# A change to a kernel

A Trainium2 kernel in Tile for eight cores. Each change is traced through the code before it is run; then its result is given, and at the end why.

## The inputs

From the reference program:

~~~python
kernel_name = 'mk_early_fusion_d1_tok_img1024_r4_2694e1'
~~~

The reference program's inputs, by name, type and shape, before any split over the cores:

~~~text
x: bfloat16 [8, 128, 128, 3]
txt: bfloat16 [8, 128, 256]
L0_tok_W: bfloat16 [768, 256]
L0_attn_Wq: bfloat16 [256, 256]
L0_attn_gq: bfloat16 [256]
L0_attn_bq: bfloat16 [256]
L0_attn_Wk: bfloat16 [256, 256]
L0_attn_gk: bfloat16 [256]
L0_attn_bk: bfloat16 [256]
L0_attn_Wv: bfloat16 [256, 256]
L0_attn_gv: bfloat16 [256]
L0_attn_bv: bfloat16 [256]
L0_attn_Wp: bfloat16 [256, 256]
L0_attn_bp: bfloat16 [256]
L0_ffn_W_fc: bfloat16 [1024, 256]
L0_ffn_ln_w: bfloat16 [1024]
L0_ffn_ln_b: bfloat16 [1024]
L0_ffn_W_proj: bfloat16 [256, 1024]
~~~

## The kernel

This version passes the check below.

~~~python
import contextlib
from concourse import mybir, masks
from concourse.replica_groups import (
    PhysicalAddress,
    get_dma_mask_from_physical,
    logical_to_physical_core_id,
)
BF = mybir.dt.bfloat16
F32 = mybir.dt.float32
ALU = mybir.AluOpType
ACT = mybir.ActivationFunctionType
AX = mybir.AxisListType
ET = mybir.EngineType
B = ("core_a", "core_b", "hbm")
NH = 1024
P = 96
def input_shard_spec():
    return {
        "x": (B, None, None, None),
        "txt": (B, None, None),
        "L0_ffn_W_fc": (B, None),
        "L0_ffn_W_proj": (None, B),
        "L0_ffn_ln_w": (B,),
        "L0_ffn_ln_b": (B,),
    }
def rank_address(arm, r):
    phys = logical_to_physical_core_id(arm.logical - arm.logical % 8 + r, arm.node_id_4)
    return PhysicalAddress.from_phys(phys, node_id=arm.node_id_4)
def kernel(tc, ins, outs):
    nc = tc.nc
    out = outs[0]
    V, S, G, T, SP = nc.vector, nc.scalar, nc.gpsimd, nc.tensor, nc.sync
    with contextlib.ExitStack() as es:
        sb = es.enter_context(tc.sbuf_pool(name="sb", bufs=1))
        tp = es.enter_context(tc.psum_pool(name="tp", bufs=2))
        mm = es.enter_context(tc.psum_pool(name="mm", bufs=2))
        big = es.enter_context(tc.psum_pool(name="big", bufs=3))
        st = es.enter_context(tc.psum_pool(name="st", bufs=1))
        es.enter_context(tc.manual_schedule(engines={ET.PE, ET.Activation, ET.DVE, ET.Pool, ET.SP}))
        x_sb = sb.tile([128, 512], BF, name="x_sb")
        wt = sb.tile([112, 8, 256], BF, name="wt")
        hA = sb.tile([P, 256], BF, name="hA")
        hB = sb.tile([P, 256], BF, name="hB")
        wn = sb.tile([128, 4, 2, 256], BF, name="wn")
        wfc = sb.tile([128, 256], BF, name="wfc")
        wpj = sb.tile([128, 2, 128], BF, name="wpj")
        vl = sb.tile([32, 128], BF, name="vl")
        vb = sb.tile([32, 128], BF, name="vb")
        bp = sb.tile([P, 256], BF, name="bp")
        junk = sb.tile([128, 256], BF, name="junk")
        eps = sb.tile([128, 1], F32, name="eps")
        V.memset(junk[:], 0.0)
        V.memset(eps[:], 1e-5)
        scr = sb.tile([128, 1], F32, name="scr")
        S.activation(scr[:], eps[:], ACT.Sqrt)
        V.memset(x_sb[:, 0:64], 0.0)
        V.memset(x_sb[:, 448:512], 0.0)
        V.memset(wt[0:16], 0.0)
        V.memset(vl[:], 0.0)
        V.memset(vb[:], 0.0)
        SP.dma_start(out=x_sb[:, 64:448], in_=ins["x"][0].rearrange("p w c -> p (w c)"))
        SP.dma_start(out=wt[16:112], in_=ins["L0_tok_W"].rearrange("(g p) h -> p g h", g=8))
        SP.dma_start(out=hB[:], in_=ins["txt"][0, 32:128])
        SP.dma_start(out=hA[64:96], in_=ins["txt"][0, 0:32])
        SP.dma_start(out=wfc[:], in_=ins["L0_ffn_W_fc"][:, :])
        SP.dma_start(out=wpj[:], in_=ins["L0_ffn_W_proj"].rearrange("(k p) h -> p k h", p=128))
        for i, n in enumerate("qkv"):
            SP.dma_start(out=wn[:, i], in_=ins["L0_attn_W" + n].rearrange("(k p) d -> p k d", p=128))
        for i, n in enumerate(("ffn_ln_w", "ffn_ln_b")):
            SP.dma_start(out=vl[i:i + 1], in_=ins["L0_" + n].rearrange("(k p) -> k p", p=128))
        for i, n in enumerate(("gq", "gk", "gv", "bq", "bk", "bv")):
            SP.dma_start(out=vb[2 * i:2 * i + 2], in_=ins["L0_attn_" + n].rearrange("(k p) -> k p", p=128))
        SP.dma_start(out=wn[:, 3], in_=ins["L0_attn_Wp"].rearrange("(k p) d -> p k d", p=128))
        SP.dma_start(out=bp[:], in_=ins["L0_attn_bp"].rearrange("(o d) -> o d", o=1).broadcast_to([P, 256]))
        ident = sb.tile([128, 128], BF, name="ident")
        masks.make_identity(nc, ident[:])
        stt = st.tile([128, 512], F32, name="st")
        def warm(n):
            for _ in range(n):
                T.matmul(stt[:, 256:512], junk[:, 0:128], junk[:], start=True, stop=True)
        perm = sb.tile([128, 2, 8, 8], BF, name="perm")
        V.tensor_copy(perm[:], ident[:].rearrange("p (i g t) -> p t g i", g=8, t=2))
        xT = sb.tile([128, 9 * 64], BF, name="xT")
        V.memset(xT[:, 512:576], 0.0)
        ones_f = sb.tile([128, 128], F32, name="ones_f")
        V.memset(ones_f[:], 1.0)
        ones_b = sb.tile([128, 1], BF, name="ones_b")
        V.memset(ones_b[:], 1.0)
        flo = sb.tile([128, 1], F32, name="flo")
        V.memset(flo[:], 0.5e-6 / 8)
        mhalf = sb.tile([128, 6], F32, name="mhalf")
        V.memset(mhalf[:], -0.5)
        gs = sb.tile([128, 8, 2], F32, name="gs")
        bs = sb.tile([128, 8, 12], F32, name="bs")
        wg = sb.tile([128, 8, 518], BF, name="wg")
        fg = [sb.tile([P, 7, 256], BF, name="fg%d" % c) for c in range(2)]
        cc_es = contextlib.ExitStack()
        cc = cc_es.enter_context(tc.collective(
            replica_groups=[list(range(8))],
            shared_outs=[gs[:], bs[:], wg[:], fg[0][:], fg[1][:]], sems=6))
        g = sb.tile([128, 8, 2, P + 1], BF, name="g")
        G.memset(g[:, :, :, P:P + 1], 1.0)
        qT = sb.tile([128, 518], BF, name="qT")
        G.memset(qT[:, 512:518], 1.0)
        bmask = sb.tile([128, 2, 128], BF, name="bmask")
        G.memset(bmask[:], 0.25)
        bm3 = bmask[:].rearrange("p a (j e) -> p a j e", e=16)
        G.affine_select(out=bm3, in_=bm3, pattern=[[0, 2], [-16, 8], [0, 16]], compare_op=ALU.is_ge, fill=0.0,
                        base=0, channel_multiplier=1)
        G.affine_select(out=bm3, in_=bm3, pattern=[[0, 2], [16, 8], [0, 16]], compare_op=ALU.is_ge, fill=0.0,
                        base=15, channel_multiplier=-1)
        xnT = sb.tile([128, 2, 2 * P], BF, name="xnT")
        s6 = sb.tile([P, 4, 6], F32, name="s6")
        mv = sb.tile([P, 4, 2], F32, name="mv")
        rs = sb.tile([P, 4], F32, name="rs")
        sd = sb.tile([P, 4], F32, name="sd")
        xn = sb.tile([P, 4, 256], BF, name="xn")
        def ln_scale(i):
            V.bn_aggr(mv[:, i], s6[:, i])
            S.activation(sd[:, i:i + 1], mv[:, i, 1:2], ACT.Sqrt, bias=eps[:P])
            V.reciprocal(rs[:, i:i + 1], sd[:, i:i + 1])
        def ln_apply(src, i):
            V.tensor_scalar(xn[:, i], src, mv[:, i, 0:1], rs[:, i:i + 1], op0=ALU.subtract, op1=ALU.mult)
        def ln_T(p, i):
            for k in range(2):
                T.transpose(p[:, k], xn[:, i, k * 128:(k + 1) * 128], ident[:P, :P])
        warm(9)
        for t in range(2):
            p = tp.tile([128, 8, 64], F32, name="tp")
            pv = p[:].rearrange("c g (i j) -> c g i j", j=8)
            for j in range(8):
                c0 = 64 + 48 * j - (16, 64)[t]
                T.matmul(pv[:, :, :, j], x_sb[:, c0:c0 + 128], perm[:, t], start=True, stop=True)
            sl = slice(64 * t, 64 * t + 64)
            for h in range(2):
                (V.tensor_copy if t == 0 else S.copy)(
                    xT[sl, 256 * h:256 * h + 256], p[sl, 4 * h:4 * h + 4].rearrange("c g k -> c (g k)"))
        warm(3)
        hp = mm.tile([P, 256], F32, name="mm")
        for gi in range(8):
            T.matmul(hp[:], xT[0:112, gi * 64:gi * 64 + P], wt[:, gi], start=(gi == 0), stop=(gi == 7))
        V.bn_stats(s6[:, 1], hB[:])
        ln_scale(1)
        ln_apply(hB[:], 1)
        V.bn_stats(s6[64:96, 0], hA[64:96])
        pB = mm.tile([128, 2, P], BF, name="mm")
        ln_T(pB, 1)
        gl = sb.tile([128, 2], F32, name="gl")
        ab = sb.tile([128, 256], BF, name="ab")
        S.activation(ab[:], wfc[:], ACT.Abs, accum_out=gl[:, 0:1])
        S.activation(ab[:], wpj[:].rearrange("p k h -> p (k h)"), ACT.Abs, accum_out=gl[:, 1:2])
        cc.remote_dma_broadcast_einops(gs[:], gl[:], remote_sem=cc.sems[0], repeat="R p f -> S p R f")
        cc.wait_inc(cc.sems[0], 16, acquire=[gs[:]])
        wT = sb.tile([128, 4, 2, 256], BF, name="wT")
        def w_T(w, pool, name, copy):
            p = pool.tile([128, 2, 256], BF, name=name)
            for k in range(2):
                for eb in range(2):
                    T.transpose(p[:, k, eb * 128:(eb + 1) * 128],
                                wn[:, w, eb, k * 128:(k + 1) * 128], ident[:])
            return lambda: copy(wT[:, w], p[:])
        ev_q = w_T(0, tp, "tp", S.copy)
        ev_k = w_T(1, tp, "tp", S.copy)
        ev_v = w_T(2, big, "big", V.tensor_copy)
        qkv = [None] * 3
        for w in (2, 0, 1):
            qkv[w] = big.tile([128, 2, 2 * P], F32, name="big")
        bst = sb.tile([128, 4, 6], F32, name="bst")
        bl = sb.tile([128, 12], F32, name="bl")
        def qkv_mm(w, eb, c):
            for k in range(2):
                T.matmul(qkv[w][:, eb, c * P:(c + 1) * P], wT[:, w, k, eb * 128:(eb + 1) * 128],
                         xnT[:, k, c * P:(c + 1) * P], start=(k == 0), stop=(k == 1))
        def qkv_st(j):
            V.bn_stats(bst[:, j], qkv[j // 2][:, j % 2])
        V.bn_stats(s6[0:64, 0], hp[0:64])
        V.bn_aggr(mv[:, 0], s6[:, 0])
        S.activation(sd[:, 0:1], mv[:, 0, 1:2], ACT.Sqrt, bias=eps[:P])
        S.copy(hA[0:64], hp[0:64])
        ev_q()
        ev_k()
        V.tensor_copy(xnT[:, :, P:2 * P], pB[:])
        V.reciprocal(rs[:, 0:1], sd[:, 0:1])
        ln_apply(hA[:], 0)
        ev_v()
        pA = mm.tile([128, 2, P], BF, name="mm")
        ln_T(pA, 0)
        V.tensor_copy(xnT[:, :, 0:P], pA[:])
        for w, c in ((0, 1), (2, 1), (0, 0), (2, 0), (1, 1), (1, 0)):
            for eb in range(2):
                qkv_mm(w, eb, c)
        T.matmul(stt[:, 0:16], ones_f[:], gs[:].rearrange("p r f -> p (r f)"), start=True, stop=True)
        sq = sb.tile([128, 4, 2 * P], BF, name="sq")
        for eb in range(2):
            S.activation(sq[:, 2 * eb], qkv[2][:, eb], ACT.Identity, scale=1.0 / 96, accum_out=bl[:, 4 + eb:5 + eb])
            S.activation(sq[:, 2 * eb + 1], qkv[2][:, eb], ACT.Square, scale=96.0 ** -0.5,
                         accum_out=bl[:, 10 + eb:11 + eb])
        th = sb.tile([128, 2, 8], F32, name="th")
        tpos = sb.tile([128, 2], F32, name="tpos")
        for i in range(2):
            S.activation(th[:, i], stt[:, 0:16].rearrange("p (r f) -> p f r", f=2)[:, i], ACT.Identity,
                         scale=0.5 / (256 * NH), bias=flo[:], accum_out=tpos[:, i:i + 1])
        for j in range(4):
            qkv_st(j)
        bview = bst[:].rearrange("p j (h t) -> p t (j h)", t=3)
        e2 = sb.tile([128, 8], F32, name="e2")
        V.tensor_mul(e2[:], bview[:, 1], bview[:, 1])
        V.tensor_reduce(bl[:, 0:4], bview[:, 1].rearrange("p (j q) -> p j q", q=2), axis=AX.X, op=ALU.add)
        V.scalar_tensor_tensor(e2[:], bview[:, 2], 1.0 / 96, e2[:], op0=ALU.mult, op1=ALU.add)
        V.tensor_reduce(bl[:, 6:10], e2[:].rearrange("p (j q) -> p j q", q=2), axis=AX.X, op=ALU.add)
        cc.remote_dma_broadcast_einops(bs[:], bl[:], remote_sem=cc.sems[1], repeat="R p f -> S p R f")
        cc.wait_inc(cc.sems[1], 16, acquire=[bs[:]])
        vp = tp.tile([128, 2, 32], BF, name="tp")
        T.transpose(vp[:, 0], vl[:], ident[:32, :32])
        T.transpose(vp[:, 1], vb[:], ident[:32, :32])
        ev_p = w_T(3, tp, "tp", S.copy)
        py = [mm.tile([P, 256], F32, name="mm") for _ in range(2)]
        for c, h in enumerate((hA, hB)):
            T.matmul(py[c][:], ident[:P, :P], h[:], start=True, stop=False)
            T.matmul(py[c][:], ident[:P, :P], bp[:], start=False, stop=False)
        lnv = sb.tile([128, 1], F32, name="lnv")
        lnvb = sb.tile([128, 2], BF, name="lnvb")
        gm = sb.tile([128, 2, 6], F32, name="gm")
        b4 = sb.tile([128, 6], F32, name="b4")
        S.mul(lnv[:], vp[:, 0, 0:1], NH ** 0.5)
        S.mul(lnvb[:, 0:1], vp[:, 0, 0:1], NH ** 0.5)
        S.copy(lnvb[:, 1:2], vp[:, 0, 1:2])
        S.activation(b4[:], vp[:, 1, 6:12], ACT.Copy, scale=4.0, bias=-4.0)
        S.mul(gm[:, 0], vp[:, 1, 0:6], 4.0 * 16 ** 0.5)
        ev_p()
        S.activation(scr[:], eps[:], ACT.Sigmoid)
        qn = sb.tile([128, 2, 256], BF, name="qn")
        qb = sb.tile([128, 2, 256], BF, name="qb")
        ws = (wfc[:], wpj[:].rearrange("p k h -> p (k h)"))
        def q_lo(i):
            V.tensor_scalar(qb[:, i], ws[i], -1.0, tpos[:, i:i + 1], op0=ALU.mult, op1=ALU.is_gt)
        def q_hi(i):
            V.scalar_tensor_tensor(qn[:, i], ws[i], tpos[:, i:i + 1], qb[:, i], op0=ALU.is_gt, op1=ALU.subtract)
        q_lo(0)
        q_hi(0)
        q_lo(1)
        warm(7)
        qp = [tp.tile([128, 2, 128], BF, name="tp") for _ in range(2)]
        def q_T(i):
            for k in range(2):
                T.transpose(qp[i][:, k], qn[:, i, k * 128:(k + 1) * 128], ident[:])
        bsum = sb.tile([128, 2, 6], F32, name="bsum")
        for i in range(2):
            V.tensor_reduce(bsum[:, i], bs[:, :, 6 * i:6 * i + 6].rearrange("p r b -> p b r"), axis=AX.X, op=ALU.add)
        bv = sb.tile([128, 6], F32, name="bv")
        V.scalar_tensor_tensor(bv[:], bsum[:, 0], 1.0 / 16, bsum[:, 0], op0=ALU.mult, op1=ALU.mult)
        V.tensor_sub(bv[:], bsum[:, 1], bv[:])
        V.tensor_scalar(bv[:], bv[:], 0.0, 16e-5, op0=ALU.max, op1=ALU.add)
        V.scalar_tensor_tensor(gm[:, 1], bsum[:, 0], 1.0 / 16, gm[:, 0], op0=ALU.mult, op1=ALU.mult)
        br = sb.tile([128, 6], F32, name="br")
        for js in (slice(4, 6), slice(0, 4)):
            G.tensor_tensor(br[:, js], bv[:, js], mhalf[:, js], op=ALU.pow)
        q_hi(1)
        qpT = sb.tile([128, 256], BF, name="qpT")
        q_T(0)
        V.tensor_copy(qT[:, 0:256], qp[0][:].rearrange("p a b -> p (a b)"))
        warm(4)
        q_T(1)
        qps = qp[1][:].rearrange("p a b -> p (a b)")
        warm(3)
        sc = sb.tile([128, 2, 6], F32, name="sc")
        bi = sb.tile([128, 6], F32, name="bi")
        def coef_s(js, n):
            V.tensor_mul(sc[:, :, js], gm[:, :, js], br[:, js].unsqueeze(1).broadcast_to([128, 2, n]))
        def coef_b(js):
            V.tensor_sub(bi[:, js], b4[:, js], sc[:, 1, js])
        coef_s(slice(4, 6), 2)
        V.tensor_copy(qpT[:], qps)
        coef_b(slice(4, 6))
        V.tensor_scalar(qT[:, 256:512], qps, lnv[:], None, op0=ALU.mult)
        pub = tp.tile([128, 4], F32, name="tp")
        for k in range(2):
            T.matmul(pub[:, 2 * k:2 * k + 2], qpT[:, k * 128:(k + 1) * 128], lnvb[:], start=True, stop=True)
        V.tensor_copy(qT[:, 513:517], pub[:])
        warm(4)
        cc.remote_dma_broadcast_einops(wg[:], qT[:], remote_sem=cc.sems[2], repeat="R p f -> S p R f")
        cc.wait_inc(cc.sems[2], 16, acquire=[wg[:]])
        coef_s(slice(0, 4), 4)
        coef_b(slice(0, 4))
        vT = sb.tile([128, 2, 2 * P], BF, name="vT")
        qs = sb.tile([128, 2, 2 * P], BF, name="qs")
        ks = sb.tile([128, 2, 2 * P], BF, name="ks")
        vs = sb.tile([P, 2, 2, 128], BF, name="vs")
        vv = sb.tile([128, 2, 128], BF, name="vv")
        M = sb.tile([128, 2, 256], BF, name="M")
        qk = sb.tile([128, 2, 2 * P], BF, name="qk")
        def sig(d, w, eb):
            j = 2 * w + eb
            S.activation(d[:, eb], qkv[w][:, eb], ACT.Sigmoid, bias=bi[:, j:j + 1], scale=sc[:, 0, j:j + 1])
        pt = [tp.tile([P, 2, 128], BF, name="tp") for _ in range(2)]
        pm = []
        for eb in range(2):
            sig(vT, 2, eb)
            for c in range(2):
                T.transpose(pt[eb][:, c], vT[:, eb, c * P:(c + 1) * P], ident[:])
            V.tensor_copy(vs[:, eb], pt[eb][:])
            warm(1)
        for eb in range(2):
            sig(qs, 0, eb)
            sig(ks, 1, eb)
        pvv = (stt[:, 0:128], big.tile([128, 128], F32, name="big")[:])
        for eb in range(2):
            for c in range(2):
                T.matmul(pvv[eb], vs[:, eb, c], vs[:, eb, c], start=(c == 0), stop=(c == 1))
            V.tensor_mul(vv[:, eb], pvv[eb], bmask[:, eb])
        V.tensor_mul(qk[:, 0], qs[:, 0], ks[:, 0])
        for eb in range(2):
            pm.append(tp.tile([128, 256], F32, name="tp"))
            T.matmul(pm[eb][:], vv[:, eb], wT[:, 3, eb], start=True, stop=True)
        V.tensor_copy(M[:, 0], pm[0][:])
        V.tensor_mul(qk[:, 1], qs[:, 1], ks[:, 1])
        V.tensor_copy(M[:, 1], pm[1][:])
        for eb in range(2):
            for c in range(2):
                T.matmul(py[c][:], qk[:, eb, c * P:(c + 1) * P], M[:, eb], start=False, stop=(eb == 1))
        S.activation(scr[:], eps[:], ACT.Sqrt)
        x2T = sb.tile([128, 2, 2 * P], BF, name="x2T")
        ubf = sb.tile([128, 4], F32, name="ubf")
        ubc = sb.tile([128, 4], BF, name="ubc")
        V.bn_stats(s6[:, 2], py[0][:])
        V.bn_aggr(mv[:, 2], s6[:, 2])
        S.activation(sd[:, 2:3], mv[:, 2, 1:2], ACT.Sqrt, bias=eps[:P])
        V.bn_stats(s6[:, 3], py[1][:])
        V.reciprocal(rs[:, 2:3], sd[:, 2:3])
        V.bn_aggr(mv[:, 3], s6[:, 3])
        S.activation(sd[:, 3:4], mv[:, 3, 1:2], ACT.Sqrt, bias=eps[:P])
        S.activation(scr[:], eps[:], ACT.Gelu)
        warm(7)
        ln_apply(py[0][:], 2)
        V.reciprocal(rs[:, 3:4], sd[:, 3:4])
        V.tensor_reduce(ubf[:], wg[:, :, 513:517].rearrange("p r f -> p f r"), axis=AX.X, op=ALU.add)
        G.tensor_copy(ubc[:], ubf[:])
        p2 = [tp.tile([128, 2, P], BF, name="tp") for _ in range(2)]
        ln_T(p2[0], 2)
        V.tensor_copy(x2T[:, :, 0:P], p2[0][:])
        ln_apply(py[1][:], 3)
        junk2 = sb.tile([P, P], BF, name="junk2")
        s2 = sb.tile([P, 2], F32, name="s2")
        pg = []
        pu = stt[:].rearrange("p (f a b) -> p f a b", f=2, b=128)
        def rows():
            for f in range(2):
                for k in range(2):
                    T.matmul(pu[:, f, k], ubc[:, 2 * k + f:2 * k + f + 1].broadcast_to([128, 128]), ident[:],
                             start=True, stop=True)
        def ffn1(c, j4):
            cs = slice(c * P, (c + 1) * P)
            if True:
                pf = big.tile([128, 4, P], F32, name="big")
                for i in range(4):
                    for k in range(2):
                        T.matmul(pf[:, i], wg[:, 4 * j4 + i, k * 128:(k + 1) * 128], x2T[:, k, cs],
                                 start=(k == 0), stop=(k == 1))
                js = slice(4 * j4, 4 * j4 + 4)
                S.activation(g[:, js, c, 0:P], pf[:], ACT.Gelu)
        ss = []
        def ffn_stats(c):
            ss.append(big.tile([P, P + 1], F32, name="big"))
            for j in range(8):
                T.matmul(ss[c][:], g[:, j, c, 0:P], g[:, j, c], start=(j == 0), stop=(j == 7))
        def ffn2(c, js):
            if js[0] == 0:
                pg.append(tp.tile([P, 256], F32, name="tp"))
            for j in js:
                T.matmul(pg[c][:], g[:, j, c, 0:P], wg[:, j, 256:512], start=(j == 0), stop=(j == 7))
        rm = sb.tile([P, 1], F32, name="rm")
        f1 = sb.tile([P, 2, 256], F32, name="f1")
        mg = sb.tile([P, 2], F32, name="mg")
        vg = sb.tile([P, 2], F32, name="vg")
        rg = sb.tile([P, 2], F32, name="rg")
        f2 = [sb.tile([P, 256], BF, name="f2%d" % c) for c in range(2)]
        def ffn_var(c):
            c1 = slice(c, c + 1)
            s1 = ss[c][:, P:P + 1]
            V.tensor_scalar(mg[:, c1], s1, -1.0 / NH, None, op0=ALU.mult)
            V.scalar_tensor_tensor(junk2[:], ss[c][:, 0:P], NH * 1e-5, ident[:P, :P], op0=ALU.add, op1=ALU.mult,
                                   accum_out=s2[:, c1])
            V.tensor_scalar(vg[:, c1], s1, mg[:, c1], None, op0=ALU.mult)
            V.tensor_scalar(vg[:, c1], s2[:, c1], vg[:, c1], NH * 1e-5, op0=ALU.add, op1=ALU.max)
            G.tensor_tensor(rg[:, c1], vg[:, c1], mhalf[:P, c1], op=ALU.pow)
        def send(c):
            o = out[:, c * P:(c + 1) * P, :].rearrange("r p f -> p r f")
            for arm in tc.SwitchCoreId([ET.Pool, ET.SP], n=128):
                me = arm.logical % 8
                to = rank_address(arm, 0)
                if me:
                    mask = get_dma_mask_from_physical(arm.pa.phys, to.phys)
                    cc.remote_dma(fg[c][:, me - 1], f2[c][:], remote_sem=cc.sems[3 + c], pid=to.pnc,
                                  routing_id=to.rid, dma_engine_mask=mask,
                                  local_sem=None if c else cc.sems[5])
                    if c:
                        cc.wait_inc(cc.sems[5], bin(mask).count("1"), acquire_for_writing=[f2[0][:]],
                                    block_collective=True)
                else:
                    n = sum(bin(get_dma_mask_from_physical(rank_address(arm, r).phys, to.phys)).count("1")
                            for r in range(1, 8))
                    SP.dma_start(out=o[:, 0], in_=f2[c][:])
                    cc.wait_inc(cc.sems[3 + c], n, acquire=[fg[c][:]])
                    SP.dma_start(out=o[:, 1:8], in_=fg[c][:])
        ub = sb.tile([128, 512], BF, name="ub")
        hb = sb.tile([P, 2, 256], F32, name="hb")
        rows()
        ffn1(0, 0)
        V.tensor_copy(ub[:], stt[:])
        ln_T(p2[1], 3)
        V.tensor_copy(x2T[:, :, P:2 * P], p2[1][:])
        for c in range(2):
            V.tensor_add(hb[:, c], py[c][:], ub[:P, 256:512])
        ffn1(0, 1)
        ffn1(1, 0)
        ffn1(1, 1)
        ffn_stats(0)
        ffn2(0, range(2))
        ffn_stats(1)
        ffn2(0, range(2, 8))
        ffn2(1, range(8))
        ffn_var(0)
        ffn_var(1)
        V.scalar_tensor_tensor(f1[:, 0], ub[:P, 0:256], mg[:, 0:1], pg[0][:], op0=ALU.mult, op1=ALU.add)
        V.tensor_mul(rm[:], rg[:, 1:2], mg[:, 1:2])
        V.scalar_tensor_tensor(f2[0][:], f1[:, 0], rg[:, 0:1], hb[:, 0], op0=ALU.mult, op1=ALU.add)
        send(0)
        V.scalar_tensor_tensor(f1[:, 1], ub[:P, 0:256], rm[:], hb[:, 1], op0=ALU.mult, op1=ALU.add)
        V.scalar_tensor_tensor(f2[1][:], pg[1][:], rg[:, 1:2], f1[:, 1], op0=ALU.mult, op1=ALU.add)
        send(1)
        cc_es.close()
~~~

## The check

Each version is built for the chip and then run in the instruction-level simulator with its race detector on. The run must end, and the outputs must be finite and agree with the reference within bounds. A version can fail by a data race, a semaphore race, a deadlock, NaN or inf, wrong values, a read of memory that it has not written, or a refusal by the build. The simulator fills memory that was never written with NaN and refuses most reads of bytes that still belong to an earlier tile. Tile gives a tile its slot at its first write; tiles of one tag take their slots in the order in which the code first writes them, while other ready work may be reordered; a deadlock over slots is found when the kernel is built.

## Change 1, to the kernel above

~~~diff
--- before.py
+++ after.py
@@ -91,13 +91,14 @@
         mhalf = sb.tile([128, 6], F32, name="mhalf")
         V.memset(mhalf[:], -0.5)
         gs = sb.tile([128, 8, 2], F32, name="gs")
-        bs = sb.tile([128, 8, 12], F32, name="bs")
+        bsv = sb.tile([128, 8, 4], F32, name="bsv")
+        bs = sb.tile([128, 8, 8], F32, name="bs")
         wg = sb.tile([128, 8, 518], BF, name="wg")
         fg = [sb.tile([P, 7, 256], BF, name="fg%d" % c) for c in range(2)]
         cc_es = contextlib.ExitStack()
         cc = cc_es.enter_context(tc.collective(
             replica_groups=[list(range(8))],
-            shared_outs=[gs[:], bs[:], wg[:], fg[0][:], fg[1][:]], sems=6))
+            shared_outs=[gs[:], bsv[:], bs[:], wg[:], fg[0][:], fg[1][:]], sems=7))
         g = sb.tile([128, 8, 2, P + 1], BF, name="g")
         G.memset(g[:, :, :, P:P + 1], 1.0)
         qT = sb.tile([128, 518], BF, name="qT")
@@ -166,7 +167,8 @@
         for w in (2, 0, 1):
             qkv[w] = big.tile([128, 2, 2 * P], F32, name="big")
         bst = sb.tile([128, 4, 6], F32, name="bst")
-        bl = sb.tile([128, 12], F32, name="bl")
+        bl = sb.tile([128, 8], F32, name="bl")
+        blv = sb.tile([128, 4], F32, name="blv")
         def qkv_mm(w, eb, c):
             for k in range(2):
                 T.matmul(qkv[w][:, eb, c * P:(c + 1) * P], wT[:, w, k, eb * 128:(eb + 1) * 128],
@@ -178,28 +180,40 @@
         S.activation(sd[:, 0:1], mv[:, 0, 1:2], ACT.Sqrt, bias=eps[:P])
         S.copy(hA[0:64], hp[0:64])
         ev_q()
-        ev_k()
         V.tensor_copy(xnT[:, :, P:2 * P], pB[:])
         V.reciprocal(rs[:, 0:1], sd[:, 0:1])
         ln_apply(hA[:], 0)
         ev_v()
         pA = mm.tile([128, 2, P], BF, name="mm")
+        T.matmul(stt[:, 0:16], ones_f[:], gs[:].rearrange("p r f -> p (r f)"), start=True, stop=True)
         ln_T(pA, 0)
         V.tensor_copy(xnT[:, :, 0:P], pA[:])
-        for w, c in ((0, 1), (2, 1), (0, 0), (2, 0), (1, 1), (1, 0)):
-            for eb in range(2):
-                qkv_mm(w, eb, c)
-        T.matmul(stt[:, 0:16], ones_f[:], gs[:].rearrange("p r f -> p (r f)"), start=True, stop=True)
-        sq = sb.tile([128, 4, 2 * P], BF, name="sq")
-        for eb in range(2):
-            S.activation(sq[:, 2 * eb], qkv[2][:, eb], ACT.Identity, scale=1.0 / 96, accum_out=bl[:, 4 + eb:5 + eb])
-            S.activation(sq[:, 2 * eb + 1], qkv[2][:, eb], ACT.Square, scale=96.0 ** -0.5,
-                         accum_out=bl[:, 10 + eb:11 + eb])
         th = sb.tile([128, 2, 8], F32, name="th")
         tpos = sb.tile([128, 2], F32, name="tpos")
         for i in range(2):
             S.activation(th[:, i], stt[:, 0:16].rearrange("p (r f) -> p f r", f=2)[:, i], ACT.Identity,
                          scale=0.5 / (256 * NH), bias=flo[:], accum_out=tpos[:, i:i + 1])
+        ev_k()
+        for w, c in ((2, 1), (0, 1), (2, 0), (0, 0), (1, 1), (1, 0)):
+            for eb in range(2):
+                qkv_mm(w, eb, c)
+        qn = sb.tile([128, 2, 256], BF, name="qn")
+        qb = sb.tile([128, 2, 256], BF, name="qb")
+        ws = (wfc[:], wpj[:].rearrange("p k h -> p (k h)"))
+        def q_lo(i):
+            V.tensor_scalar(qb[:, i], ws[i], -1.0, tpos[:, i:i + 1], op0=ALU.mult, op1=ALU.is_gt)
+        def q_hi(i):
+            V.scalar_tensor_tensor(qn[:, i], ws[i], tpos[:, i:i + 1], qb[:, i], op0=ALU.is_gt, op1=ALU.subtract)
+        q_lo(0)
+        q_lo(1)
+        q_hi(0)
+        sq = sb.tile([128, 4, 2 * P], BF, name="sq")
+        for eb in range(2):
+            S.activation(sq[:, 2 * eb], qkv[2][:, eb], ACT.Identity, scale=1.0 / 96, accum_out=blv[:, eb:eb + 1])
+            S.activation(sq[:, 2 * eb + 1], qkv[2][:, eb], ACT.Square, scale=96.0 ** -0.5,
+                         accum_out=blv[:, 2 + eb:3 + eb])
+        cc.remote_dma_broadcast_einops(bsv[:], blv[:], remote_sem=cc.sems[6], repeat="R p f -> S p R f")
+        cc.wait_inc(cc.sems[6], 16, acquire=[bsv[:]])
         for j in range(4):
             qkv_st(j)
         bview = bst[:].rearrange("p j (h t) -> p t (j h)", t=3)
@@ -207,9 +221,10 @@
         V.tensor_mul(e2[:], bview[:, 1], bview[:, 1])
         V.tensor_reduce(bl[:, 0:4], bview[:, 1].rearrange("p (j q) -> p j q", q=2), axis=AX.X, op=ALU.add)
         V.scalar_tensor_tensor(e2[:], bview[:, 2], 1.0 / 96, e2[:], op0=ALU.mult, op1=ALU.add)
-        V.tensor_reduce(bl[:, 6:10], e2[:].rearrange("p (j q) -> p j q", q=2), axis=AX.X, op=ALU.add)
+        V.tensor_reduce(bl[:, 4:8], e2[:].rearrange("p (j q) -> p j q", q=2), axis=AX.X, op=ALU.add)
         cc.remote_dma_broadcast_einops(bs[:], bl[:], remote_sem=cc.sems[1], repeat="R p f -> S p R f")
         cc.wait_inc(cc.sems[1], 16, acquire=[bs[:]])
+        q_hi(1)
         vp = tp.tile([128, 2, 32], BF, name="tp")
         T.transpose(vp[:, 0], vl[:], ident[:32, :32])
         T.transpose(vp[:, 1], vb[:], ident[:32, :32])
@@ -229,59 +244,66 @@
         S.mul(gm[:, 0], vp[:, 1, 0:6], 4.0 * 16 ** 0.5)
         ev_p()
         S.activation(scr[:], eps[:], ACT.Sigmoid)
-        qn = sb.tile([128, 2, 256], BF, name="qn")
-        qb = sb.tile([128, 2, 256], BF, name="qb")
-        ws = (wfc[:], wpj[:].rearrange("p k h -> p (k h)"))
-        def q_lo(i):
-            V.tensor_scalar(qb[:, i], ws[i], -1.0, tpos[:, i:i + 1], op0=ALU.mult, op1=ALU.is_gt)
-        def q_hi(i):
-            V.scalar_tensor_tensor(qn[:, i], ws[i], tpos[:, i:i + 1], qb[:, i], op0=ALU.is_gt, op1=ALU.subtract)
-        q_lo(0)
-        q_hi(0)
-        q_lo(1)
-        warm(7)
         qp = [tp.tile([128, 2, 128], BF, name="tp") for _ in range(2)]
         def q_T(i):
             for k in range(2):
                 T.transpose(qp[i][:, k], qn[:, i, k * 128:(k + 1) * 128], ident[:])
         bsum = sb.tile([128, 2, 6], F32, name="bsum")
-        for i in range(2):
-            V.tensor_reduce(bsum[:, i], bs[:, :, 6 * i:6 * i + 6].rearrange("p r b -> p b r"), axis=AX.X, op=ALU.add)
         bv = sb.tile([128, 6], F32, name="bv")
-        V.scalar_tensor_tensor(bv[:], bsum[:, 0], 1.0 / 16, bsum[:, 0], op0=ALU.mult, op1=ALU.mult)
-        V.tensor_sub(bv[:], bsum[:, 1], bv[:])
-        V.tensor_scalar(bv[:], bv[:], 0.0, 16e-5, op0=ALU.max, op1=ALU.add)
-        V.scalar_tensor_tensor(gm[:, 1], bsum[:, 0], 1.0 / 16, gm[:, 0], op0=ALU.mult, op1=ALU.mult)
         br = sb.tile([128, 6], F32, name="br")
-        for js in (slice(4, 6), slice(0, 4)):
-            G.tensor_tensor(br[:, js], bv[:, js], mhalf[:, js], op=ALU.pow)
-        q_hi(1)
-        qpT = sb.tile([128, 256], BF, name="qpT")
-        q_T(0)
-        V.tensor_copy(qT[:, 0:256], qp[0][:].rearrange("p a b -> p (a b)"))
-        warm(4)
-        q_T(1)
-        qps = qp[1][:].rearrange("p a b -> p (a b)")
-        warm(3)
         sc = sb.tile([128, 2, 6], F32, name="sc")
         bi = sb.tile([128, 6], F32, name="bi")
-        def coef_s(js, n):
+        v_, qk_ = slice(4, 6), slice(0, 4)
+        def var(js, step):
+            if step == 0:
+                V.scalar_tensor_tensor(bv[:, js], bsum[:, 0, js], 1.0 / 16, bsum[:, 0, js], op0=ALU.mult, op1=ALU.mult)
+            elif step == 1:
+                V.tensor_sub(bv[:, js], bsum[:, 1, js], bv[:, js])
+            else:
+                V.tensor_scalar(bv[:, js], bv[:, js], 0.0, 16e-5, op0=ALU.max, op1=ALU.add)
+        def bpow(js):
+            G.tensor_tensor(br[:, js], bv[:, js], mhalf[:, 0:2], op=ALU.pow)
+        def gmean(js):
+            V.scalar_tensor_tensor(gm[:, 1, js], bsum[:, 0, js], 1.0 / 16, gm[:, 0, js], op0=ALU.mult, op1=ALU.mult)
+        def coef_s(js, n=2):
             V.tensor_mul(sc[:, :, js], gm[:, :, js], br[:, js].unsqueeze(1).broadcast_to([128, 2, n]))
         def coef_b(js):
             V.tensor_sub(bi[:, js], b4[:, js], sc[:, 1, js])
-        coef_s(slice(4, 6), 2)
+        qpT = sb.tile([128, 256], BF, name="qpT")
+        pub = tp.tile([128, 4], F32, name="tp")
+        qps = qp[1][:].rearrange("p a b -> p (a b)")
+        q_T(0)
+        S.copy(qT[:, 0:256], qp[0][:].rearrange("p a b -> p (a b)"))
+        warm(8)
+        q_T(1)
+        warm(3)
+        V.tensor_reduce(bsum[:, :, v_], bsv[:].rearrange("p r (a b) -> p a b r", b=2), axis=AX.X, op=ALU.add)
+        for step in range(3):
+            var(v_, step)
+        bpow(v_)
+        gmean(v_)
+        for i in range(2):
+            V.tensor_reduce(bsum[:, i, qk_], bs[:, :, 4 * i:4 * i + 4].rearrange("p r b -> p b r"), axis=AX.X,
+                            op=ALU.add)
+        var(qk_, 0)
         V.tensor_copy(qpT[:], qps)
-        coef_b(slice(4, 6))
-        V.tensor_scalar(qT[:, 256:512], qps, lnv[:], None, op0=ALU.mult)
-        pub = tp.tile([128, 4], F32, name="tp")
+        var(qk_, 1)
+        gmean(qk_)
+        var(qk_, 2)
+        for eb in range(2):
+            bpow(slice(eb, 4, 2))
+        S.mul(qT[:, 256:512], qps, lnv[:])
         for k in range(2):
             T.matmul(pub[:, 2 * k:2 * k + 2], qpT[:, k * 128:(k + 1) * 128], lnvb[:], start=True, stop=True)
+        warm(6)
+        coef_s(v_)
         V.tensor_copy(qT[:, 513:517], pub[:])
-        warm(4)
+        coef_b(v_)
         cc.remote_dma_broadcast_einops(wg[:], qT[:], remote_sem=cc.sems[2], repeat="R p f -> S p R f")
         cc.wait_inc(cc.sems[2], 16, acquire=[wg[:]])
-        coef_s(slice(0, 4), 4)
-        coef_b(slice(0, 4))
+        for eb in range(2):
+            coef_s(slice(eb, 4, 2))
+            coef_b(slice(eb, 4, 2))
         vT = sb.tile([128, 2, 2 * P], BF, name="vT")
         qs = sb.tile([128, 2, 2 * P], BF, name="qs")
         ks = sb.tile([128, 2, 2 * P], BF, name="ks")
~~~

### Trace

1. The hunks in order.
 - Hunk 1: `bs` shrinks to [128, 8, 8]; `bsv` [128, 8, 4] is new and joins `shared_outs`; `sems` goes from 6 to 7.
 - Hunk 2: `bl` shrinks to 8 columns; `blv` [128, 4] is new.
 - Hunk 3: `ev_k()` moves after the `th` activations; the `gs` matmul into `stt[:, 0:16]` moves before `ln_T(pA, 0)`; the `qkv_mm` order changes; `q_lo(0)`, `q_lo(1)`, `q_hi(0)` come earlier; V statistics go to `blv` and are broadcast on `sems[6]`.
 - Hunk 4: squares go to `bl[:, 4:8]`; `q_hi(1)` follows the second wait.
 - Hunk 5: coefficient work is split by column slices; `qT[:, 0:256]` and `qT[:, 256:512]` are now written by ACT; `pub` is declared earlier; pow uses `mhalf[:, 0:2]`; warm counts change.

2. Statistics layout. `blv[:, eb:eb + 1]` holds V sums in 0..1 and `blv[:, 2 + eb:3 + eb]` squares in 2..3. The reduce takes `"p r (a b) -> p a b r", b=2`, so a=0 is sums, a=1 is squares, b is eb, and r has 8 entries. Its output `bsum[:, :, v_]` is [128, 2, 2], columns 4 and 5 of both rows, as before. For q and k, `bl[:, 0:4]` and `bl[:, 4:8]` are read back by `bs[:, :, 4 * i:4 * i + 4]` into `bsum[:, i, qk_]`. All 12 entries of `bsum`, all 8 of `bl` and all 4 of `blv` are written before they are read.

3. Is any old index left? `bs` had 12 columns with 6*i slices; the printed reads all use 4*i. `sc`, `bi`, `gm`, `b4`, `br` and `bv` keep six columns, and `sig` uses j = 2*w + eb. `slice(0, 4, 2)` covers 0 and 2; `slice(1, 4, 2)` covers 1 and 3; `v_` covers 4 and 5. Together these are exactly six columns, each with two entries, matching `mhalf[:, 0:2]` and `n=2`.

4. Arithmetic of `var`. Step 0 gives bsum0²/16, step 1 gives bsum1 minus that, step 2 takes the max with 0 and adds 16e-5. The old chain computed the same. `bpow(v_)` follows all three steps; for q and k the steps run 0, 1, 2 with `gmean` between, which reads only `bsum` and `gm[:, 0]`. `coef_s` comes after `gmean` and the pow, and `coef_b` after `coef_s`. The values agree.

5. Semaphores. Indices used are 0, 1, 2, 3+c (3, 4), 5 and 6; seven exist. `sems[6]` is incremented only by the `bsv` broadcast and waited for once at 16, the count every other eight-rank broadcast uses. `bs` stays alone on `sems[1]`. No two transfers share a count, so one broadcast cannot satisfy the other's wait. Neither `blv` nor `bl` is rewritten after its send.

6. Can the earlier `gs` matmul close a cycle? PE now waits for `gs` before `ln_T(pA, 0)`. `gs` arrives from every core's `gl`, made by two `ACT.Abs` activations placed before that point. These ACT instructions wait on weights and, in queue order, on earlier copies of `xT` and the `ln_scale(1)` square root; none needs `pA`. After it, ACT runs `ev_q`, then the `th` pair (needs `stt`), then `ev_k`. PE reaches w=1 only in the last two entries of the order, which need `ev_k`. The chain runs forward only.

7. DVE in the same region. `V.tensor_copy(xnT[:, :, 0:P], pA[:])` waits on PE, then `q_lo(0)` waits on `tpos` from ACT. ACT's `th` work needs only the `stt` matmul, already issued on PE before `ln_T`. `q_lo(1)` writes `qb[:, 1]`, read later by `q_hi(1)`; the halves do not collide. `tpos` is written once.

8. Slots of `big` (3). First writes: `w_T(2)`, qkv[2], qkv[0], qkv[1]. The fourth takes the slot that `ev_v()` on DVE frees, which precedes the pA copy PE already needed. The tile order in creation (2, 0, 1) matches the new write order too.

9. Slots of `tp` (2). After `w_T(0)` and `w_T(1)`: `vp` needs `ev_q`; `w_T(3)` needs `ev_k`, both early on ACT. qp[0] replaces `vp`, read by five ACT instructions before `ev_p()`. qp[1] replaces `w_T(3)`, freed by `ev_p()`. `pub` is declared early but first written after `q_T(1)`; it replaces qp[0], freed by `S.copy(qT[:, 0:256], ...)`. That copy waits only for `q_T(0)`, so no cycle.

10. pt[0] then replaces qp[1], whose readers are `V.tensor_copy(qpT[:], qps)` and `S.mul(qT[:, 256:512], qps, lnv[:])`. PE's first write of pt[0] comes after a sigmoid queued behind that `S.mul`. pt[1] replaces `pub`, read by DVE's `qT[:, 513:517]` copy, which precedes DVE's `vs` copies. That copy sits behind `coef_s(v_)`, which waits on Pool's first pow; the pow depends on DVE instructions issued earlier. This closes as well.

11. `stt` bank. The matmul to columns 0:16 is a lone start/stop group, read by `th`. The next PE writes there are `warm(8)`, far later, and Tile orders same-bank accesses of different engines. The Trainium skill's PSUM page says a first matmul clears written-bits for the whole bank, not data; no open accumulation lives in `stt` across these warms. `pvv[0]` runs its two matmuls without one between.

12. Operand legality. `S.mul` takes `lnv[:]`, an fp32 [128, 1] per-partition value; the Trainium skill's ScalarE page allows scale as a per-partition pointer. It reads a bf16 PSUM tile and writes bf16 SBUF. Whether the `mul` wrapper accepts that pointer is not printed; a small risk. Pool's pow has SBUF operands only, with step 2. The 4-D reduce input is three free dimensions over SBUF, and accumulators are fp32. The DVE operands in the changed lines all start at partition 0.

13. Completeness of `qT`. Pool writes 512:518, ACT 0:256 and 256:512, DVE 513:517. All precede the broadcast in code, so Tile's dependencies cover them. `qn[:, 1]` is written by `q_hi(1)` before `q_T(1)`. Space growth is 16 bytes per partition from `blv` less the same from `bl`, with `bs` and `bsv` together unchanged, so nothing is strained.

14. Weighing: no certain fault is found. The riskiest new access is the remotely written `bsv`, read by DVE's reduce; `cc.wait_inc(cc.sems[6], 16, acquire=[bsv[:]])` closes it. The remaining doubt is a builder check on strided slices or the pointer multiplier. The forecast is that the version will pass.

Verdict before the run: it passes the check (chance of passing: 85 in 100).

### Result

The version passed the check.

## Why change 1 passed

A near version read memory that it had not written, or went out of bounds:

~~~text
concourse.bass_interp.WorkerFailure: Worker process crashed during simulation: 1 (exit code 1), 2 (exit code 1), 3 (exit code 1), 4 (exit code 1), 5 (exit code 1), 6 (exit code 1), 7 (exit code 1), 8 (exit code 1)
Worker 1 raised RuntimeError: Attempt to read data for sbuf tensor wT_250 (id: 43) accessed memory that's uninitialized
(The other workers' errors are in this exception's `raised`, and on stderr.)
~~~

From that version to this one:

~~~diff
--- before.py
+++ after.py
@@ -189,7 +189,4 @@
         ln_T(pA, 0)
         V.tensor_copy(xnT[:, :, 0:P], pA[:])
-        for w, c in ((2, 1), (0, 1), (2, 0), (0, 0), (1, 1), (1, 0)):
-            for eb in range(2):
-                qkv_mm(w, eb, c)
         th = sb.tile([128, 2, 8], F32, name="th")
         tpos = sb.tile([128, 2], F32, name="tpos")
@@ -198,4 +195,7 @@
                          scale=0.5 / (256 * NH), bias=flo[:], accum_out=tpos[:, i:i + 1])
         ev_k()
+        for w, c in ((2, 1), (0, 1), (2, 0), (0, 0), (1, 1), (1, 0)):
+            for eb in range(2):
+                qkv_mm(w, eb, c)
         qn = sb.tile([128, 2, 256], BF, name="qn")
         qb = sb.tile([128, 2, 256], BF, name="qb")
~~~

`ev_k()` is the only writer of `wT[:, 1]`. Its copy sat beside `ev_q()` before the change and now follows the two `th` activations, so the `qkv_mm` calls with w=1 could easily have come ahead of it. What keeps this version right is that the loop over `((2, 1), (0, 1), (2, 0), (0, 0), (1, 1), (1, 0))` is written after `ev_k()`. Then (1, 1) and (1, 0) read `wT[:, 1]` with a write before them in program order.

The near version had the same loop before `th`, and so before `ev_k()`. The message names `wT_250` as uninitialized: the slices w=0 and w=2 had been written by `ev_q()` and `ev_v()`, while w=1 had not, so (1, 1) is likely the read that stopped it. Tile builds a dependency from the accesses as the code writes them; a read ahead of its only write gets no wait on that write. That rule comes from the code's order and how Tile tracks it, and the message agrees.

The old kernel was protected by `ev_k()` standing directly after `ev_q()`. On the new statistics path, `acquire=[bsv[:]]` makes the reduce wait for 16 on `sems[6]`, which no other transfer raises.

The trace in hindsight. Step 6 closed the decisive place, though only as a question of deadlock: it places `ev_k` after the `th` pair and says w=1 comes "only in the last two entries of the order, which need `ev_k`". It never asked whether the write stands before the read, and step 14 ranked `bsv` riskiest instead.

Step 12 is false in "Pool's pow has SBUF operands only, with step 2": `bpow(v_)` uses `slice(4, 6)`, step 1; only the two q/k calls use step 2.

Step 12's doubt about `S.mul` with a pointer and step 14's about strided slices rested on code that is not printed; the pass settles them for the build and simulator, not for a chip.

To carry over. When an evacuation copy such as `ev_k()` is moved later, find every reader of the slice it writes and check that each still comes after it in program order, since Tile cannot make a read wait for a write that the code places later.
